# A change to a kernel

A Trainium2 kernel in raw Bass. Each change is traced through the code before it is run; then its result is given, and at the end why.

## The inputs

From the reference program:

~~~python
kernel_name = 'mk_adaln_d2_jaxref_r8_61f287'
~~~

The reference program's inputs, by name, type and shape:

~~~text
L0_attn_hidden_states: float32 [4, 256, 256]
L0_attn_Wz: float32 [256, 4096]
L0_attn_Wx: float32 [256, 4096]
L0_attn_WB: float32 [256, 1024]
L0_attn_WC: float32 [256, 1024]
L0_attn_Wdt: float32 [256, 64]
L0_attn_conv_w: float32 [6144, 4]
L0_attn_conv_b: float32 [6144]
L0_attn_dt_bias: float32 [64]
L0_attn_A_log: float32 [64]
L0_attn_D: float32 [64]
L0_attn_norm_w: float32 [4096]
L0_attn_Wout: float32 [4096, 256]
L0_ffn_gate_w: float32 [16, 256]
L0_ffn_w_gate: float32 [16, 256, 176]
L0_ffn_w_up: float32 [16, 256, 176]
L0_ffn_w_down: float32 [16, 176, 256]
L0_ffn_ws_gate: float32 [256, 352]
L0_ffn_ws_up: float32 [256, 352]
L0_ffn_ws_down: float32 [352, 256]
L0_c: float32 [4, 256]
L0_wmod: float32 [256, 1536]
L1_attn_Wq: float32 [256, 256]
L1_attn_Wk: float32 [256, 256]
L1_attn_Wv: float32 [256, 256]
L1_attn_Wo: float32 [256, 256]
L1_ffn_router_w: float32 [16, 256]
L1_ffn_router_bias: float32 [16]
L1_ffn_expert_gate_w: float32 [16, 128, 256]
L1_ffn_expert_up_w: float32 [16, 128, 256]
L1_ffn_expert_down_w: float32 [16, 256, 128]
L1_ffn_shared_gate_w: float32 [128, 256]
L1_ffn_shared_up_w: float32 [128, 256]
L1_ffn_shared_down_w: float32 [256, 128]
L1_c: float32 [4, 256]
L1_wmod: float32 [256, 1536]
~~~

## The kernel

This version passes the check below. Parts that the changes do not touch are left out, as marked.

~~~python
from contextlib import ExitStack
import concourse.bass as bass
from concourse import mybir
F32 = mybir.dt.float32
F32R = mybir.dt.float32r
U32 = mybir.dt.uint32
ALU = mybir.AluOpType
ACT = mybir.ActivationFunctionType
AX = mybir.AxisListType.X
P = 128
B, S, D = 4, 256, 256
NT = B * S // P
KD = D // P
# ... lines 14 to 19 left out
E0, I0, CAP, IT = 16, 176, 128, 88
IS = 352
NIS = IS // IT
E1, F1, K1 = 16, 128, 4
# ... lines 24 to 33 left out
def build(nc, A, out):
    with ExitStack() as ctx:
# ... lines 36 to 39 left out
        bank = [ctx.enter_context(nc.psum_tensor(f"bank{i}", [P, 512], F32)) for i in range(8)]
        const = sb("const", [P, C_ALL])
        ident = const[:, C_ID:C_ID + P]
        tri_gt = const[:, C_GT:C_GT + P]
        tri_le = const[:, C_LE:C_LE + P]
        ones = const[:, C_ONE:C_ONE + P]
        causal3 = const[:, C_LE:C_LE + 3 * P]
        tri_lt = const[:, C_LT:C_LT + P]
        neg_mask = const[:, C_NEG:C_NEG + P]
        iota = const[:, C_IOTA:C_IOTA + P]
# ... lines 50 to 52 left out
        hT_hi = sb("hT_hi", [P, KD, NT * P], F32R)
        hT_lo = sb("hT_lo", [P, KD, NT * P], F32R)
# ... lines 55 to 62 left out
        y_acc = sb("y_acc", [P, NT, D])
# ... lines 64 to 68 left out
            def take(*shape, parts=P):
                n = 1
                for s in shape:
                    n *= s
                assert at[0] + n <= size, at[0] + n
                v = arena[0:parts, at[0]:at[0] + n]
                at[0] += n
                if len(shape) == 1:
                    return v
                names = "abcd"[:len(shape)]
                return v.rearrange("p (" + " ".join(names) + ") -> p " + " ".join(names),
                                   **{c: s for c, s in zip(names, shape)})
# ... lines 81 to 85 left out
        norm_tr = sem("norm_tr")
        norm_hi = sem("norm_hi")
        norm_hT = sem("norm_hT")
# ... lines 89 to 108 left out
        def norm_pool(pool, n):
            pool.wait_ge(ld_ss, 16 * (n + 1))
            for t in range(NT):
                pool.wait_ge(norm_chain, n * NC + 2 * NT + 3 + t + 1)
                nc.gpsimd.tensor_tensor(h[:, t, :], h[:, t, :], mod[:, t // 2, 0:D], ALU.add).then_inc(norm_h, 1)
        def norm_dve_lo(dve, n, banks):
            for j in range(NT // 2):
                dve.wait_ge(norm_hi, n * NT // 2 + j + 1)
                cols = slice(2 * j * P, (2 * j + 2) * P)
                nc.vector.tensor_tensor(hT_lo[:, :, cols], banks[j % 2][:, :].rearrange("p (k t) -> p k t", k=KD),
                                        hT_hi[:, :, cols].bitcast(F32), ALU.subtract).then_inc(norm_hT, 1)
        def norm_act(act, n):
            act.wait_ge(norm_chain, n * NC + 2 * NT + 1)
            nc.scalar.activation(std[:, :], std[:, :], ACT.Sqrt).then_inc(norm_std, 1)
            act.wait_ge(norm_chain, n * NC + 2 * NT + 3)
            for t in range(NT):
                nc.scalar.activation(h[:, t, :], x[:, t, :], ACT.Identity, bias=nmr[:, t:t + 1],
                                     scale=rstd[:, t:t + 1]).then_inc(norm_x, 1)
        def norm_pe(pe, n, banks):
            for j in range(NT // 2):
                pe.wait_ge(norm_h, n * NT + 2 * j + 2)
                if j >= 2:
                    pe.wait_ge(norm_hT, n * NT // 2 + j - 1)
                for k in range(KD):
                    for q in range(2):
                        last = nc.tensor.transpose(banks[j % 2][:, (2 * k + q) * P:(2 * k + q + 1) * P],
                                                   h[:, 2 * j + q, k * P:(k + 1) * P], ident)
                last.then_inc(norm_tr, 1)
        def norm_act_copy(act, n, banks):
            for j in range(NT // 2):
                act.wait_ge(norm_tr, n * NT // 2 + j + 1)
                nc.scalar.copy(hT_hi[:, :, 2 * j * P:(2 * j + 2) * P],
                               banks[j % 2][:, :].rearrange("p (k t) -> p k t", k=KD)).then_inc(norm_hi, 1)
        def mm3(out, left, right, first, last):
            nc.tensor.matmul(out, left[0], right[0], start=first, stop=False)
            nc.tensor.matmul(out, left[0], right[1], start=False, stop=False)
            return nc.tensor.matmul(out, left[1], right[0], start=False, stop=last)
# ... lines 146 to 154 left out
        take = carver()
# ... lines 156 to 234 left out
        def mod_final(dve, layer):
# ... lines 236 to 254 left out
        with nc.Block() as block:
# ... lines 256 to 303 left out
            def _(pe):
# ... lines 305 to 332 left out
                for t in range(NT):
                    for k in range(KD):
                        ts = slice(t * P, (t + 1) * P)
# ... lines 336 to 347 left out
            def _(dve):
# ... lines 349 to 351 left out
                nc.vector.memset(y_acc[:, :, :], 0.0)
# ... lines 353 to 358 left out
                    norm_stats(0, t)
                mod_final(dve, 0)
                norm_dve(dve, 0)
# ... lines 362 to 368 stand in the diff
                                        bc(dt_bias.unsqueeze(1), [P, NT, HEADS]), ALU.add).then_inc(dt_chain, 1)
                dve.wait_ge(dt_chain, 1)
                nc.vector.scalar_tensor_tensor(out=tmp[1], in0=tmp[0], scalar=-1.0, in1=tmp[0],
# ... lines 372 to 374 left out
                nc.vector.tensor_scalar(tmp[3], tmp[1], 2.0, None, ALU.add).then_inc(dt_chain, 1)
# ... lines 376 to 394 left out
                nc.vector.scalar_tensor_tensor(out=dtf, in0=tmp[6], scalar=2.0, in1=tmp[2],
                                               op0=ALU.mult, op1=ALU.add).then_inc(dt_chain, 1)
# ... lines 397 to 401 left out
                nc.vector.tensor_copy(la_r[:, :, :], la[:, 0]).then_inc(dve_setup, 1)
                dve.wait_ge(dve_setup, 2)
                nc.vector.tensor_tensor(la[:, 1], la[:, 0], la_r[:, :, :].bitcast(F32), ALU.subtract).then_inc(dve_setup, 1)
# ... lines 405 to 410 stand in the diff
        q = {n: sem("m_" + n) for n in names}
        (pe_conv, act_tap, dve_chain, dve_conv, act_xc, pe_gate, act_sg, pe_g, dve_gm, pe_xt, act_xt, pool_xd,
         pool_xe, pool_r, pe_l, act_e, dve_m, pe_y, dve_y, pe_off, dve_off, dve_g, pool_g, pe_eft, act_eft, act_law, act_sq,
         pe_out, dve_out, pool_w) = (q[n] for n in names)
        P0, P1, W0, W1, TB, Y0, Y1, OB = bank
        STEPS = GROUPS * B
# ... lines 417 to 425 left out
        with nc.Block() as block:
# ... lines 427 to 435 left out
            def _(pe):
                def project(i, k_):
# ... lines 438 to 445 left out
                    tok = slice(b * S, (b + 1) * S)
# ... lines 447 to 503 left out
                for i in range(STEPS):
                    more = i + 1 < STEPS
# ... lines 506 to 553 left out
            def _(act):
# ... lines 555 to 563 left out
                def silu(i, p_):
                    act.wait_ge(dve_conv, 3 * i + p_ + 1)
                    if i >= 2 and p_ == 0:
                        act.wait_ge(pe_xt, 2 * (i - 1))
                        act.wait_ge(dve_y, XT * (i - 1))
                    nc.scalar.activation(xc[:, i % 2, 2 * p_:2 * p_ + 2, :], acc[:, p_], ACT.Silu).then_inc(act_xc, 1)
# ... lines 570 to 600 left out
                for i in range(STEPS):
                    more = i + 1 < STEPS
# ... lines 603 to 686 left out
            def _(dve):
# ... lines 688 to 733 left out
                for i in range(STEPS):
                    more = i + 1 < STEPS
# ... lines 736 to 761 left out
        take = carver()
        wg = take(2, 4, KD, I0)
        wu = take(2, 4, KD, I0)
        wd = take(2, 4, 2, D, parts=IT)
        wsg = take(KD, IS)
        wsu = take(KD, IS)
        wsd = take(NIS, D, parts=IT)
        gate_raw = take(D, parts=E0)
        back_t = take(2, 4, P)
        back = take(4, NT * P)
        sh_a = back[0:IT].rearrange("p e (a n) -> p (e a) n", a=2)[:, 0:NIS, :]
        xe_t = take(KD, 4 * P)
        silu_g = take(2, 2 * P, parts=IT)
        act_t = take(2, 2, P, parts=IT)
        oe = take(4, D)
        sh_s = take(2, 512, parts=IT)
        small = [take(NT, E0) for _ in range(9)]
# ... lines 779 to 783 left out
        slot = takeh(NT, 4, P)
        h_r = takeh(2, NT, D)
        wsg_r = takeh(2, KD, IS)
        wsu_r = takeh(2, KD, IS)
        gate_t = takeh(2, KD, E0)
# ... lines 789 to 801 stand in the diff
            for t in range(NT):
                nc.vector.max(m8[:, t, :], scores[:, t, :]).then_inc(chain, 1)
            for t in range(NT):
# ... lines 805 to 819 left out
        with nc.Block() as block:
            @block.sync
            def _(sp):
# ... lines 823 to 827 left out
                for eq in range(NQ):
# ... lines 829 to 833 left out
                    if eq >= 2:
                        sp.wait_ge(pe_dn, 4 * (eq - 1))
                    e4, r_ = slice(4 * eq, 4 * eq + 4), eq % 2
                    sp.dma_start(wg[:, r_], A["L0_ffn_w_gate"][e4].rearrange("e (k p) i -> p e k i", p=P)).then_inc(ld_wu[r_], 16)
                    sp.dma_start(wu[:, r_], A["L0_ffn_w_up"][e4].rearrange("e (k p) i -> p e k i", p=P)).then_inc(ld_wu[r_], 16)
                    sp.dma_start(wd[:, r_], A["L0_ffn_w_down"][e4].rearrange("e (j p) n -> p e j n", p=IT)).then_inc(ld_wu[r_], 16)
            @block.tensor
            def _(pe):
                pe.wait_ge(ld_gate, 16)
                for k in range(KD):
# ... lines 844 to 893 stand in the diff
                        for t in range(NT):
                            pe.wait_ge(dve_p, NT * eq + t + 1)
                            for s_ in range(2):
                                last = nc.tensor.matmul(bank[k][:, :], h_r[:, s_, t, k * P:(k + 1) * P],
# ... lines 898 to 952 stand in the diff
                nc.scalar.activation(rms_std, rms_std, ACT.Sqrt).then_inc(act_ms, 1)
                act.wait_ge(ld_sh, 48)
                nc.scalar.copy(wsg_r[:, 0], wsg).then_inc(act_sh, 1)
                nc.scalar.copy(wsu_r[:, 0], wsu).then_inc(act_sh, 1)
# ... lines 957 to 1015 stand in the diff
            def _(dve):
                nc.vector.tensor_reduce(rms_std, ss[:, :, :], AX, ALU.add).then_inc(dve_ms, 1)
                dve.wait_ge(dve_ms, 1)
                nc.vector.tensor_scalar(rms_std, rms_std, 1.0 / INTER, EPS, ALU.mult, ALU.add).then_inc(dve_ms, 1)
# ... lines 1020 to 1022 left out
                for t in range(NT):
                    nc.vector.scalar_tensor_tensor(out=y_acc[:, t, :], in0=y_acc[:, t, :], scalar=rms[:, t:t + 1],
# ... lines 1025 to 1028 left out
                    norm_stats(1, t)
                norm_dve(dve, 1)
                dve.wait_ge(act_gw, 1)
# ... lines 1032 to 1038 stand in the diff
                dve.wait_ge(pe_lg, 1)
                nc.vector.tensor_reduce(r_mx, lg, AX, ALU.max).then_inc(dve_rt, 1)
                dve.wait_ge(dve_rt, 1)
                nc.vector.tensor_tensor(shift, lg, bc(r_mx.unsqueeze(2), [P, NT, E0]), ALU.subtract).then_inc(dve_rt, 1)
                dve.wait_ge(act_ex, 1)
                nc.vector.tensor_reduce(r_sum, ex, AX, ALU.add).then_inc(dve_rt, 1)
                dve.wait_ge(dve_rt, 3)
                nc.vector.reciprocal(r_rec, r_sum).then_inc(dve_rt, 1)
                dve.wait_ge(dve_rt, 4)
                nc.vector.tensor_tensor(prob, ex, bc(r_rec.unsqueeze(2), [P, NT, E0]), ALU.mult).then_inc(dve_rt, 1)
                dve.wait_ge(dve_rt, 5)
# ... lines 1050 to 1065 stand in the diff
                nc.vector.tensor_scalar(qtmp, pos, CAP - 1.0, 1.0, ALU.min, ALU.add).then_inc(dve_rt, 1)
                dve.wait_ge(dve_rt, n + 2)
                nc.vector.tensor_scalar(posd, posd, -1.0, None, ALU.add).then_inc(dve_rt, 1)
                nc.vector.tensor_tensor(qpos, qtmp, sel, ALU.mult).then_inc(dve_rt, 1)
# ... lines 1070 to 1092 stand in the diff
                        if n >= 2:
                            dve.wait_ge(pe_dn, n - 1)
# ... lines 1095 to 1107 stand in the diff
        wide = take(2048)
        takeh = carver(halves, HALVES)
        w_t = takeh(4, 2, KD, D)
# ... lines 1111 to 1141 left out
        g_ = {n: sem("a_" + n) for n in names}
# ... lines 1143 to 1146 left out
        with nc.Block() as block:
# ... lines 1148 to 1161 left out
            def _(pe):
# ... lines 1163 to 1183 left out
                for t in range(NT):
# ... lines 1185 to 1187 left out
                    ts = slice(t * P, (t + 1) * P)
# ... lines 1189 to 1316 left out
            def _(dve):
# ... lines 1318 to 1368 left out
                for u in range(len(units)):
# ... lines 1370 to 1376 left out
                    if units[u][2][-1] == 3:
# ... lines 1378 to 1398 left out
                        nc.vector.tensor_tensor(x[:, t, :], x[:, t, :], otmp, ALU.add).then_inc(dve_x, 1)
        take = carver()
        r_raw = take(D, parts=E1)
        bias_row = take(E1)
        assert take(1).offset % ARENA <= 8000
        takeh = carver(halves, HALVES)
        r_t = takeh(2, KD, E1)
        gu_t = takeh(2, 2, 4, F1)
# ... lines 1407 to 1422 stand in the diff
            @block.sync
            def _(sp):
                load_gate(sp, 3)
                sp.dma_start(r_raw, A["L1_ffn_router_w"]).then_inc(ld_r, 16)
                sp.dma_start(bias_row, A["L1_ffn_router_bias"].partition_broadcast(P)).then_inc(ld_r, 16)
                load_experts(sp, 0, EARLY)
                ov = out.rearrange("b (c p) d -> p (b c) d", p=P)
                for t in range(NT):
                    sp.wait_ge(dve_x1, t + 1)
                    sp.dma_start(ov[:, t, :], x[:, t, :]).then_inc(st_out, 16)
                sp.wait_ge(st_out, 16 * NT)
            @block.tensor
            def _(pe):
                pe.wait_ge(ld_r, 32)
# ... lines 1437 to 1452 stand in the diff
                    e = order[n]
                    pe.wait_ge(ld_w1, late_all if e < EARLY else early)
                    if n:
                        pe.wait_ge(dve_wg, n)
                        pe.wait_ge(act_wd, n)
                    for s_ in range(2):
                        for k in range(KD):
                            last = nc.tensor.transpose(bank[0][:, (2 * s_ + k) * P:(2 * s_ + k + 1) * P],
                                                       w1_raw[:, e, s_, k * P:(k + 1) * P], ident)
                    last.then_inc(pe_wg, 1)
# ... lines 1463 to 1465 left out
                def up(n, th):
                    u = 2 * n + th
                    pe.wait_ge(dve_wg, n + 1)
                    if u >= 2:
                        pe.wait_ge(dve_a1, u - 1)
                    if u == 1:
                        pe.wait_ge(act_sc, 1)
                    for s_, bk in ((0, bank[2 + th]), (1, bank[4 + th])):
                        for k in range(KD):
                            tok = slice(th * 512, (th + 1) * 512)
                            last = mm3(bk[:, :], (gu_t[:, n % 2, 0, 2 * s_ + k, :], gu_t[:, n % 2, 1, 2 * s_ + k, :]),
                                       (hT_hi[:, k, tok], hT_lo[:, k, tok]), k == 0, k == KD - 1)
                    last.then_inc(pe_up1, 1)
                def down(n, th):
                    u = 2 * n + th
                    pe.wait_ge(dve_a1, u + 1)
                    pe.wait_ge(act_wd, n + 1)
                    for pr in range(2):
                        v = 2 * u + pr
                        if v >= 2:
                            w = v - 2
                            pe.wait_ge(*((act_y1, w + 1) if w < 4 else (dve_y1, 2 * (w - 4) + 2)))
                        for q_ in range(2):
                            last = nc.tensor.matmul(bank[6 + pr][:, q_ * D:(q_ + 1) * D],
                                                    a_sb[:, th, (2 * pr + q_) * P:(2 * pr + q_ + 1) * P], dn_t[:, n % 2, :],
# ... lines 1491 to 1496 stand in the diff
                    if n + 1 < NE:
                        weights(n + 1)
                    down(n, 0)
                    if n + 1 < NE:
                        up(n + 1, 0)
                    down(n, 1)
                    if n + 1 < NE:
                        up(n + 1, 1)
            @block.gpsimd
            def _(pool):
# ... lines 1507 to 1518 stand in the diff
                        act.wait_ge(pe_up1, 2 * (n - 1))
                    nc.scalar.copy(gu_t[:, n % 2, 0].rearrange("p a b -> p (a b)"), bank[0][:, :]).then_inc(act_wg, 1)
                    act.wait_ge(pe_wd, n + 1)
                    if n >= 2:
# ... lines 1523 to 1528 stand in the diff
                        act.wait_ge(pe_up1, u + 1)
                        if u >= 2:
                            act.wait_ge(dve_a1, u - 1)
                        nc.scalar.activation(s_sb[:, th], bank[2 + th][:, :], ACT.Silu).then_inc(act_s1, 1)
                        if th == 0 and n + 1 < NE:
                            weights(n + 1)
                    if n == 0:
                        for v in range(4):
                            act.wait_ge(pe_dn1, v + 1)
                            nc.scalar.copy(y_acc[:, 2 * v:2 * v + 2, :],
                                           bank[6 + v % 2][:, :].rearrange("p (a b) -> p a b", a=2)).then_inc(act_y1, 1)
            @block.vector
            def _(dve):
# ... lines 1542 to 1552 stand in the diff
                        dve.wait_ge(pe_up1, 2 * (n - 1))
                    nc.vector.tensor_tensor(gu_t[:, n % 2, 1].rearrange("p a b -> p (a b)"), bank[0][:, :],
                                            gu_t[:, n % 2, 0].rearrange("p a b -> p (a b)").bitcast(F32),
                                            ALU.subtract).then_inc(dve_wg, 1)
                def product(u):
                    th = u % 2
                    dve.wait_ge(act_s1, u + 1)
                    if u >= 2:
                        dve.wait_ge(pe_dn1, 2 * (u - 1))
                    nc.vector.tensor_tensor(a_sb[:, th], bank[4 + th][:, :], s_sb[:, th], ALU.mult).then_inc(dve_a1, 1)
                def sums(u):
                    n, th = u // 2, u % 2
# ... lines 1565 to 1641 left out
def kernel(**inputs):
# ... lines 1643 to 1653 left out
    aps["const"] = nc.dram_tensor("const_in", arrays["const_in"].shape, F32, kind="ExternalInput").ap()
# ... lines 1655 to 1659 left out
~~~

## The check

Each version is built for the chip and then run in the instruction-level simulator with its race detector on. The run must end, and the outputs must be finite and agree with the reference within bounds. A version can fail by a data race, a semaphore race, a deadlock, NaN or inf, wrong values, a read of memory that it has not written, or a refusal by the build. The simulator fills memory that was never written with NaN and refuses most reads of bytes that still belong to an earlier tile. The race detector takes semaphore waits and drains, with what follows from them, as order. Queue order serves between TensorE's matmuls and transposes, except in the row-tile case below; on another engine it does not order a compute instruction's write after an earlier compute instruction's read, whatever the distance. It also counts as data races, when nothing orders them, two engines on one PSUM bank and 32-partition quadrant, reads included; two matmuls from different row tiles of one tiling mode into one bank and quadrant; and two Pool instructions in which different Q7 cores both read or both write the same 16 partitions, the cores being counted from each operand's start partition. A wait on an engine's compute instruction covers its earlier compute instructions. Most reads of SBUF or PSUM bytes last written under another tensor's name are refused, padding included.

## Change 1, to the kernel above

~~~diff
--- before.py
+++ after.py
@@ -362,7 +362,6 @@
                 dve.wait_ge(act_wdt, 1)
                 nc.vector.tensor_tensor(wdt_r[:, 1], wdt, wdt_r[:, 0].bitcast(F32), ALU.subtract).then_inc(dve_wdt, 1)
                 norm_dve_lo(dve, 0, bank[0:2])
-                mod_final(dve, 1)
                 dve.wait_ge(pe_dt, 1)
                 v3 = [t_.rearrange("p (t n) -> p t n", t=NT) for t_ in tmp]
                 nc.vector.tensor_tensor(v3[0], bank[4][:, :].rearrange("p (t n) -> p t n", t=NT),
@@ -405,6 +404,7 @@
                 dve.wait_ge(act_ef, 1)
                 nc.vector.tensor_tensor(dte, ef, dt.rearrange("p (b c) n -> p b c n", c=2)[:, :, 0, :],
                                         ALU.mult).then_inc(dve_setup, 1)
+                mod_final(dve, 1)
         names = ("pe_conv act_tap dve_chain dve_conv act_xc pe_gate act_sg pe_g dve_gm pe_xt act_xt pool_xd "
                  "pool_xe pool_r pe_l act_e dve_m pe_y dve_y pe_off dve_off dve_g pool_g pe_ef act_ef act_law act_sq "
                  "pe_out dve_out pool_w").split()
@@ -789,13 +789,15 @@
         ld_wu = [sem("ld_wu_even"), sem("ld_wu_odd")]
         act_sh, pool_sh, act_h, pool_h, dve_gw = (sem(n) for n in (
             "act_sh", "pool_sh", "act_h", "pool_h", "dve_gw"))
+        lg_t = back_t.rearrange("p r e c -> p (r e c)")[0:E0, :]
+        cum = take(NT - 1, E0)
         pool_res = sem("pool_res")
         names = ("ld_gate ld_sh dve_ms act_ms dve_res pe_gw act_gw pe_lg dve_rt act_ex dve_sel pe_pos "
-                 "dve_pos pe_sg act_sg dve_sa pe_sd act_sy dve_p dve_q pe_disp act_xe pe_q act_qt pe_up act_s dve_a "
+                 "dve_pos pe_lgt act_lgt dve_cum pe_sg act_sg dve_sa pe_sd act_sy dve_p dve_q pe_disp act_xe pe_q act_qt pe_up act_s dve_a "
                  "pe_dn act_oe pe_comb dve_y").split()
         f = {n: sem("f_" + n) for n in names}
         (ld_gate, ld_sh, dve_ms, act_ms, dve_res, pe_gw, act_gw, pe_lg, dve_rt, act_ex, dve_sel, pe_pos,
-         dve_pos, pe_sg, act_sg, dve_sa, pe_sd, act_sy, dve_p, dve_q, pe_disp, act_xe, pe_q, act_qt, pe_up, act_s,
+         dve_pos, pe_lgt, act_lgt, dve_cum, pe_sg, act_sg, dve_sa, pe_sd, act_sy, dve_p, dve_q, pe_disp, act_xe, pe_q, act_qt, pe_up, act_s,
          dve_a, pe_dn, act_oe, pe_comb, dve_y) = (f[n] for n in names)
         NQ = E0 // 4
         def topk_select(dve, scores, k, chain, n0, eq, sel, m8, i8, i8f):
@@ -844,50 +846,58 @@
                     last = nc.tensor.transpose(bank[4][:, k * E0:(k + 1) * E0], gate_raw[:, k * P:(k + 1) * P],
                                                ident[0:E0, 0:E0])
                 last.then_inc(pe_gw, 1)
-                norm_pe(pe, 1, bank[0:2])
+                norm_pe(pe, 1, bank[6:8])
+                pe.wait_ge(pool_sh, 2)
+                def shared_up(u):
+                    th, j = u // NIS, u % NIS
+                    pe.wait_ge(norm_hT, NT // 2 + (NT // 4) * (th + 1))
+                    if u >= 2:
+                        pe.wait_ge(dve_sa, u - 1)
+                    tok, ij = slice(th * 512, (th + 1) * 512), slice(j * IT, (j + 1) * IT)
+                    for w, bk in ((wsg_r, bank[u % 2]), (wsu_r, bank[2 + u % 2])):
+                        for k in range(KD):
+                            last = mm3(bk[0:IT, :], (w[:, 0, k, ij], w[:, 1, k, ij]),
+                                       (hT_hi[:, k, tok], hT_lo[:, k, tok]), k == 0, k == KD - 1)
+                    last.then_inc(pe_sg, 1)
+                def shared_down(u):
+                    pe.wait_ge(dve_sa, NIS * (u // 4 + 1))
+                    if u >= 2:
+                        pe.wait_ge(act_sy, u - 1)
+                    for j in range(NIS):
+                        last = nc.tensor.matmul(bank[6 + u % 2][:, 0:D], sh_a[:, j, u % 4 * P:(u % 4 + 1) * P], wsd[:, j, :],
+                                                start=j == 0, stop=j == NIS - 1)
+                    last.then_inc(pe_sd, 1)
+                for u in range(NIS):
+                    shared_up(u)
                 pe.wait_ge(dve_gw, 1)
                 pe.wait_ge(norm_hT, 2 * NT // 2)
+                for th in range(2):
+                    tok = slice(th * 512, (th + 1) * 512)
+                    for k in range(KD):
+                        last = mm3(bank[4 + th][0:E0, :], (gate_t[:, 0, k, :], gate_t[:, 1, k, :]),
+                                   (hT_hi[:, k, tok], hT_lo[:, k, tok]), k == 0, k == KD - 1)
+                    last.then_inc(pe_lgt, 1)
+                shared_down(0)
+                shared_down(1)
+                pe.wait_ge(act_lgt, 2)
                 for t in range(NT):
-                    for k in range(KD):
-                        ts = slice(t * P, (t + 1) * P)
-                        last = mm3(bank[5][:, t * E0:(t + 1) * E0], (hT_hi[:, k, ts], hT_lo[:, k, ts]),
-                                   (gate_t[:, 0, k, :], gate_t[:, 1, k, :]), k == 0, k == KD - 1)
+                    last = nc.tensor.transpose(bank[5][:, t * E0:(t + 1) * E0], lg_t[:, t * P:(t + 1) * P],
+                                               ident[0:E0, 0:E0])
                 last.then_inc(pe_lg, 1)
-                pe.wait_ge(pool_sh, 2)
-                pe.wait_ge(ld_sh, 48)
-                for th in range(2):
-                    for j in range(NIS):
-                        u = NIS * th + j
-                        if u >= 2:
-                            pe.wait_ge(dve_sa, u - 1)
-                        tok, ij = slice(th * 512, (th + 1) * 512), slice(j * IT, (j + 1) * IT)
-                        for w, bk in ((wsg_r, bank[u % 2]), (wsu_r, bank[2 + u % 2])):
-                            for k in range(KD):
-                                last = mm3(bk[0:IT, :], (w[:, 0, k, ij], w[:, 1, k, ij]),
-                                           (hT_hi[:, k, tok], hT_lo[:, k, tok]), k == 0, k == KD - 1)
-                        last.then_inc(pe_sg, 1)
-                    for t in range(4):
-                        u = 4 * th + t
-                        pe.wait_ge(dve_sa, NIS * (th + 1))
-                        if u >= 2:
-                            pe.wait_ge(act_sy, u - 1)
-                        for j in range(NIS):
-                            last = nc.tensor.matmul(bank[6 + u % 2][:, 0:D], sh_a[:, j, t * P:(t + 1) * P], wsd[:, j, :],
-                                                    start=j == 0, stop=j == NIS - 1)
-                        last.then_inc(pe_sd, 1)
-                pe.wait_ge(dve_sel, 1)
+                shared_down(2)
+                shared_down(3)
+                shared_up(NIS)
+                shared_up(NIS + 1)
+                pe.wait_ge(dve_sel, 2)
                 sel = small[4]
-                for t in range(NT):
-                    for s_ in range(t):
-                        nc.tensor.matmul(bank[5][:, P + t * E0:P + (t + 1) * E0], ones, sel[:, s_, :],
-                                         start=s_ == 0, stop=False)
-                    last = nc.tensor.matmul(bank[5][:, P + t * E0:P + (t + 1) * E0], tri_lt, sel[:, t, :],
-                                            start=t == 0, stop=True)
-                last.then_inc(pe_pos, 1)
-                pe.wait_ge(dve_sa, 2 * NIS)
-                pe.wait_ge(act_sy, 2 * 4)
-                pe.wait_ge(pool_h, 1)
-                for eq in range(NQ):
+                pos = bank[5][:, P:2 * P]
+                nc.tensor.matmul(pos, tri_lt, sel.rearrange("p t e -> p (t e)"), start=True, stop=False)
+                nc.tensor.matmul(pos[:, E0:], ones, cum.rearrange("p t e -> p (t e)"), start=False, stop=True).then_inc(pe_pos, 1)
+                for u in range(NIS + 2, 2 * NIS):
+                    shared_up(u)
+                for u in range(4, 8):
+                    shared_down(u)
+                def dispatch(eq):
                     for k in range(KD):
                         if eq:
                             pe.wait_ge(act_xe, 2 * eq)
@@ -898,55 +908,69 @@
                                                         slot[:, t].rearrange("p e c -> p (e c)"),
                                                         start=t + s_ == 0, stop=t == NT - 1 and s_ == 1)
                         last.then_inc(pe_disp, 1)
-                    for t in range(NT):
-                        u = NT * eq + t
-                        pe.wait_ge(dve_q, u + 1)
-                        if t >= 2:
-                            pe.wait_ge(act_qt, u - 1)
-                        elif eq:
-                            pe.wait_ge(dve_y, NT * eq - 1 + t)
-                        for e in range(4):
-                            last = nc.tensor.transpose(bank[2 + t % 2][:, e * P:(e + 1) * P], back_t[:, t % 2, e, :], ident)
-                        last.then_inc(pe_q, 1)
-                    def up(e):
-                        n = 4 * eq + e
-                        pe.wait_ge(act_xe, 2 * (eq + 1))
-                        pe.wait_ge(ld_wu[eq % 2], 48 * (eq // 2 + 1))
-                        if n >= 2:
-                            pe.wait_ge(dve_a, n - 1)
-                        if n == 1:
-                            pe.wait_ge(dve_pos, 1)
-                        for w, o in ((wg, 0), (wu, 2)):
-                            for j in range(2):
-                                for k in range(KD):
-                                    last = nc.tensor.matmul(bank[4 + n % 2][0:IT, (o + j) * P:(o + j + 1) * P],
-                                                            w[:, eq % 2, e, k, j * IT:(j + 1) * IT],
-                                                            xe_t[:, k, e * P:(e + 1) * P], start=k == 0, stop=k == KD - 1)
-                        last.then_inc(pe_up, 1)
-                    def down(e):
-                        n = 4 * eq + e
-                        pe.wait_ge(dve_a, n + 1)
-                        if n >= 2:
-                            pe.wait_ge(act_oe, n - 1)
+                def turn_back(u):
+                    pe.wait_ge(dve_q, u + 1)
+                    if u >= 2:
+                        pe.wait_ge(act_qt, u - 1)
+                    for e in range(4):
+                        last = nc.tensor.transpose(bank[2 + u % 2][:, e * P:(e + 1) * P], back_t[:, u % 2, e, :], ident)
+                    last.then_inc(pe_q, 1)
+                def up(n):
+                    eq, e = n // 4, n % 4
+                    pe.wait_ge(act_xe, 2 * (eq + 1))
+                    pe.wait_ge(ld_wu[eq % 2], 48 * (eq // 2 + 1))
+                    if n >= 2:
+                        pe.wait_ge(dve_a, n - 1)
+                    if n == 1:
+                        pe.wait_ge(dve_pos, 1)
+                    for w, o in ((wg, 0), (wu, 2)):
                         for j in range(2):
-                            last = nc.tensor.matmul(bank[6 + n % 2][:, 0:D], act_t[:, n % 2, j, :], wd[:, eq % 2, e, j, :],
-                                                    start=j == 0, stop=j == 1)
-                        last.then_inc(pe_dn, 1)
-                    up(0)
+                            for k in range(KD):
+                                last = nc.tensor.matmul(bank[4 + n % 2][0:IT, (o + j) * P:(o + j + 1) * P],
+                                                        w[:, eq % 2, e, k, j * IT:(j + 1) * IT],
+                                                        xe_t[:, k, e * P:(e + 1) * P], start=k == 0, stop=k == KD - 1)
+                    last.then_inc(pe_up, 1)
+                def down(n):
+                    eq, e = n // 4, n % 4
+                    pe.wait_ge(dve_a, n + 1)
+                    if e >= 2:
+                        pe.wait_ge(act_oe, n - 1)
+                    elif eq:
+                        pe.wait_ge(dve_y, NT * eq - 1 + e)
+                    for j in range(2):
+                        last = nc.tensor.matmul(bank[6 + n % 2][:, 0:D], act_t[:, n % 2, j, :], wd[:, eq % 2, e, j, :],
+                                                start=j == 0, stop=j == 1)
+                    last.then_inc(pe_dn, 1)
+                def combine(u):
+                    eq, t = u // NT, u % NT
+                    pe.wait_ge(act_oe, 4 * (eq + 1))
+                    pe.wait_ge(act_qt, u + 1)
+                    if t >= 2:
+                        pe.wait_ge(dve_y, u - 1)
                     for e in range(4):
-                        if e < 3:
-                            up(e + 1)
-                        down(e)
-                    for t in range(NT):
-                        u = NT * eq + t
-                        pe.wait_ge(act_oe, 4 * (eq + 1))
-                        pe.wait_ge(act_qt, NT * (eq + 1))
-                        if t >= 2:
-                            pe.wait_ge(dve_y, u - 1)
-                        for e in range(4):
-                            last = nc.tensor.matmul(bank[2 + t % 2][:, 0:D], back[:, e, t * P:(t + 1) * P], oe[:, e, :],
-                                                    start=e == 0, stop=e == 3)
-                        last.then_inc(pe_comb, 1)
+                        last = nc.tensor.matmul(bank[6 + t % 2][:, 0:D], back[:, e, t * P:(t + 1) * P], oe[:, e, :],
+                                                start=e == 0, stop=e == 3)
+                    last.then_inc(pe_comb, 1)
+                pe.wait_ge(dve_sa, 2 * NIS)
+                pe.wait_ge(act_sy, 2 * 4)
+                pe.wait_ge(pool_h, 1)
+                dispatch(0)
+                for u in range(NT):
+                    turn_back(u)
+                up(0)
+                for eq in range(NQ):
+                    for n in range(4 * eq, 4 * eq + 4):
+                        if n % 4 < 3:
+                            up(n + 1)
+                        down(n)
+                    if eq + 1 < NQ:
+                        dispatch(eq + 1)
+                    for u in range(NT * eq, NT * (eq + 1)):
+                        combine(u)
+                        if eq + 1 < NQ:
+                            turn_back(u + NT)
+                    if eq + 1 < NQ:
+                        up(4 * eq + 4)
             @block.scalar
             def _(act):
                 act.wait_ge(dve_ms, 2)
@@ -957,59 +981,75 @@
                 act.wait_ge(pe_gw, 1)
                 nc.scalar.copy(gate_t[:, 0].rearrange("p k e -> p (k e)"), bank[4][:, 0:KD * E0]).then_inc(act_gw, 1)
                 norm_act(act, 1)
-                norm_act_copy(act, 1, bank[0:2])
+                norm_act_copy(act, 1, bank[6:8])
+                def shared_silu(u):
+                    act.wait_ge(pe_sg, u + 1)
+                    if u >= 2:
+                        act.wait_ge(dve_sa, u - 1)
+                    nc.scalar.activation(sh_s[:, u % 2], bank[u % 2][0:IT, :], ACT.Silu).then_inc(act_sg, 1)
+                def shared_y(u):
+                    act.wait_ge(pe_sd, u + 1)
+                    nc.scalar.copy(y_acc[:, u, :], bank[6 + u % 2][:, 0:D]).then_inc(act_sy, 1)
+                for u in range(NIS):
+                    shared_silu(u)
+                for th in range(2):
+                    act.wait_ge(pe_lgt, th + 1)
+                    nc.scalar.copy(lg_t[:, th * 512:(th + 1) * 512], bank[4 + th][0:E0, :]).then_inc(act_lgt, 1)
+                for u in range(4):
+                    shared_y(u)
                 act.wait_ge(dve_rt, 2)
                 nc.scalar.activation(small[1], small[0], ACT.Exp).then_inc(act_ex, 1)
+                for u in range(NIS, 2 * NIS):
+                    shared_silu(u)
                 nc.scalar.copy(h_r[:, 0], h[:, :, :]).then_inc(act_h, 1)
-                for th in range(2):
-                    for j in range(NIS):
-                        u = NIS * th + j
-                        act.wait_ge(pe_sg, u + 1)
-                        if u >= 2:
-                            act.wait_ge(dve_sa, u - 1)
-                        nc.scalar.activation(sh_s[:, u % 2], bank[u % 2][0:IT, :], ACT.Silu).then_inc(act_sg, 1)
-                    for t in range(4):
-                        u = 4 * th + t
-                        act.wait_ge(pe_sd, u + 1)
-                        nc.scalar.copy(y_acc[:, u, :], bank[6 + u % 2][:, 0:D]).then_inc(act_sy, 1)
-                for eq in range(NQ):
+                for u in range(4, 8):
+                    shared_y(u)
+                def slots_in(eq):
                     for k in range(KD):
                         act.wait_ge(pe_disp, 2 * eq + k + 1)
                         if eq:
                             act.wait_ge(pe_up, 4 * eq)
                         nc.scalar.copy(xe_t[:, k], bank[k][:, :]).then_inc(act_xe, 1)
-                    for t in range(NT):
-                        u = NT * eq + t
-                        act.wait_ge(pe_q, u + 1)
-                        if eq:
-                            act.wait_ge(pe_comb, NT * eq)
-                        else:
-                            act.wait_ge(pe_sd, 2 * 4)
-                        nc.scalar.copy(back[:, :, t * P:(t + 1) * P],
-                                       bank[2 + t % 2][:, :].rearrange("p (e c) -> p e c", e=4)).then_inc(act_qt, 1)
-                    def silu(e):
-                        n = 4 * eq + e
-                        act.wait_ge(pe_up, n + 1)
-                        if n >= 2:
-                            act.wait_ge(dve_a, n - 1)
-                        nc.scalar.activation(silu_g[:, n % 2], bank[4 + n % 2][0:IT, 0:2 * P], ACT.Silu).then_inc(act_s, 1)
-                    silu(0)
+                def back_copy(u):
+                    t = u % NT
+                    act.wait_ge(pe_q, u + 1)
+                    if u >= NT:
+                        act.wait_ge(pe_comb, u - NT + 1)
+                    else:
+                        act.wait_ge(pe_sd, 2 * 4)
+                    nc.scalar.copy(back[:, :, t * P:(t + 1) * P],
+                                   bank[2 + t % 2][:, :].rearrange("p (e c) -> p e c", e=4)).then_inc(act_qt, 1)
+                def silu(n):
+                    act.wait_ge(pe_up, n + 1)
+                    if n >= 2:
+                        act.wait_ge(dve_a, n - 1)
+                    nc.scalar.activation(silu_g[:, n % 2], bank[4 + n % 2][0:IT, 0:2 * P], ACT.Silu).then_inc(act_s, 1)
+                slots_in(0)
+                for u in range(NT):
+                    back_copy(u)
+                silu(0)
+                for eq in range(NQ):
                     for e in range(4):
                         if e < 3:
-                            silu(e + 1)
+                            silu(4 * eq + e + 1)
                         act.wait_ge(pe_dn, 4 * eq + e + 1)
                         if eq:
                             act.wait_ge(pe_comb, NT * eq)
                         nc.scalar.copy(oe[:, e, :], bank[6 + e % 2][:, 0:D]).then_inc(act_oe, 1)
+                    if eq + 1 < NQ:
+                        slots_in(eq + 1)
+                        for u in range(NT * (eq + 1), NT * (eq + 2)):
+                            back_copy(u)
+                        silu(4 * eq + 4)
             @block.gpsimd
             def _(pool):
                 for t in range(NT):
                     pool.wait_ge(dve_res, t + 1)
                     nc.gpsimd.tensor_tensor(x[:, t, :], x[:, t, :], y_acc[:, t, :], ALU.add).then_inc(pool_res, 1)
-                norm_pool(pool, 1)
                 for i_, (w, wr) in enumerate(((wsg, wsg_r), (wsu, wsu_r))):
                     pool.wait_ge(act_sh, i_ + 1)
                     nc.gpsimd.tensor_tensor(wr[:, 1], w, wr[:, 0].bitcast(F32), ALU.subtract).then_inc(pool_sh, 1)
+                norm_pool(pool, 1)
                 pool.wait_ge(act_h, 1)
                 nc.gpsimd.tensor_tensor(h_r[:, 1], h[:, :, :], h_r[:, 0].bitcast(F32), ALU.subtract).then_inc(pool_h, 1)
             @block.vector
@@ -1032,7 +1072,15 @@
                 nc.vector.tensor_tensor(gate_t[:, 1].rearrange("p k e -> p (k e)"), bank[4][:, 0:KD * E0],
                                         gate_t[:, 0].rearrange("p k e -> p (k e)").bitcast(F32),
                                         ALU.subtract).then_inc(dve_gw, 1)
-                norm_dve_lo(dve, 1, bank[0:2])
+                norm_dve_lo(dve, 1, bank[6:8])
+                def shared(u):
+                    dve.wait_ge(act_sg, u + 1)
+                    if u >= NIS:
+                        dve.wait_ge(pe_sd, 4)
+                    nc.vector.tensor_tensor(sh_a[:, u % NIS, :], bank[2 + u % 2][0:IT, :], sh_s[:, u % 2],
+                                            ALU.mult).then_inc(dve_sa, 1)
+                for u in range(NIS):
+                    shared(u)
                 lg = bank[5][:, 0:P].rearrange("p (t e) -> p t e", t=NT)
                 pos = bank[5][:, P:2 * P].rearrange("p (t e) -> p t e", t=NT)
                 shift, ex, prob, eqv, sel, wt, posd, qpos, qtmp = small
@@ -1050,16 +1098,13 @@
                 n = topk_select(dve, prob, 2, dve_rt, 5, eqv, sel, m8, i8, i8f)
                 dve.wait_ge(dve_rt, n)
                 nc.vector.tensor_tensor(wt, prob, sel, ALU.mult).then_inc(dve_sel, 1)
-                def shared(th):
-                    for j in range(NIS):
-                        u = NIS * th + j
-                        dve.wait_ge(act_sg, u + 1)
-                        if th:
-                            dve.wait_ge(pe_sd, 4)
-                        nc.vector.tensor_tensor(sh_a[:, j, :], bank[2 + u % 2][0:IT, :], sh_s[:, u % 2],
-                                                ALU.mult).then_inc(dve_sa, 1)
-                shared(0)
-                shared(1)
+                nc.vector.tensor_copy(cum[:, 0, :], sel[:, 0, :]).then_inc(dve_cum, 1)
+                for t in range(1, NT - 1):
+                    dve.wait_ge(dve_cum, t)
+                    nc.vector.tensor_tensor(cum[:, t, :], cum[:, t - 1, :], sel[:, t, :],
+                                            ALU.add).then_inc(dve_cum if t < NT - 2 else dve_sel, 1)
+                for u in range(NIS, 2 * NIS):
+                    shared(u)
                 dve.wait_ge(pe_pos, 1)
                 nc.vector.scalar_tensor_tensor(out=posd, in0=pos, scalar=1.0, in1=sel, op0=ALU.add,
                                                op1=ALU.mult).then_inc(dve_rt, 1)
@@ -1070,23 +1115,29 @@
                 dve.wait_ge(dve_rt, n + 4)
                 nc.vector.tensor_scalar(qpos, qpos, -1.0, None, ALU.add).then_inc(dve_pos, 1)
                 dve.wait_ge(dve_pos, 1)
-                for eq in range(NQ):
+                def slots(eq, t):
                     if eq:
                         dve.wait_ge(pe_disp, 2 * eq)
-                    for t in range(NT):
-                        for e in range(4):
-                            last = nc.vector.tensor_scalar(slot[:, t, e, :], iota, posd[:, t, 4 * eq + e:4 * eq + e + 1],
-                                                           None, ALU.is_equal)
-                        last.then_inc(dve_p, 1)
-                    for t in range(NT):
-                        u = NT * eq + t
-                        if u >= 2:
-                            dve.wait_ge(pe_q, u - 1)
-                        for e in range(4):
-                            last = nc.vector.tensor_scalar(back_t[:, t % 2, e, :], iota,
-                                                           qpos[:, t, 4 * eq + e:4 * eq + e + 1],
-                                                           wt[:, t, 4 * eq + e:4 * eq + e + 1], ALU.is_equal, ALU.mult)
-                        last.then_inc(dve_q, 1)
+                    for e in range(4):
+                        last = nc.vector.tensor_scalar(slot[:, t, e, :], iota, posd[:, t, 4 * eq + e:4 * eq + e + 1],
+                                                       None, ALU.is_equal)
+                    last.then_inc(dve_p, 1)
+                def slots_back(u):
+                    eq, t = u // NT, u % NT
+                    if u >= 2:
+                        dve.wait_ge(pe_q, u - 1)
+                    for e in range(4):
+                        last = nc.vector.tensor_scalar(back_t[:, t % 2, e, :], iota,
+                                                       qpos[:, t, 4 * eq + e:4 * eq + e + 1],
+                                                       wt[:, t, 4 * eq + e:4 * eq + e + 1], ALU.is_equal, ALU.mult)
+                    last.then_inc(dve_q, 1)
+                for t in range(NT):
+                    slots(0, t)
+                for t in range(NT):
+                    slots_back(t)
+                dve.wait_ge(act_sy, 2 * 4)
+                for eq in range(NQ):
+                    more = eq + 1 < NQ
                     for e in range(4):
                         n = 4 * eq + e
                         dve.wait_ge(act_s, n + 1)
@@ -1095,13 +1146,19 @@
                         nc.vector.tensor_tensor(act_t[:, n % 2].rearrange("p j c -> p (j c)"),
                                                 bank[4 + n % 2][0:IT, 2 * P:4 * P], silu_g[:, n % 2],
                                                 ALU.mult).then_inc(dve_a, 1)
-                    dve.wait_ge(act_sy, 2 * 4)
+                        if more:
+                            slots(eq + 1, 2 * e)
+                            slots(eq + 1, 2 * e + 1)
+                    if more:
+                        slots_back(NT * (eq + 1))
                     for t in range(NT):
                         u = NT * eq + t
+                        if more and t + 1 < NT:
+                            slots_back(u + NT + 1)
                         dve.wait_ge(pe_comb, u + 1)
                         if eq:
                             dve.wait_ge(dve_y, u - NT + 1)
-                        nc.vector.tensor_tensor(y_acc[:, t, :], bank[2 + t % 2][:, 0:D], y_acc[:, t, :],
+                        nc.vector.tensor_tensor(y_acc[:, t, :], bank[6 + t % 2][:, 0:D], y_acc[:, t, :],
                                                 ALU.add).then_inc(dve_y, 1)
         take = carver()
         w_raw = take(4, 2, D)
@@ -1407,16 +1464,17 @@
         dn_t = take(2, D)
         s_sb = take(2, 512)
         a_sb = take(2, 512)
+        lg1_t = s_sb.rearrange("p a b -> p (a b)")[0:E1, :]
         sc1, ch1, eq1, sel1, w1, comb = (take(NT, E1) for _ in range(6))
         s1, rc1 = take(NT), take(NT)
         m8 = take(NT, 8)
         i8 = take(NT, 8).bitcast(U32)
         i8f = take(NT, 8)
-        names = ("ld_r pe_rt act_rt pe_lg act_sc dve_rt dve_comb pe_wg act_wg pe_wd act_wd pe_up act_s dve_a pe_dn "
-                 "out_a out_d dve_fin dve_x ld_out dve_r dve_wg").split()
+        names = ("ld_r act_sc dve_rt dve_comb pe_wg act_wg pe_wd act_wd pe_up act_s dve_a pe_dn "
+                 "out_a out_d dve_fin dve_x ld_out dve_wg").split()
         g_ = {n: sem("e_" + n) for n in names}
-        (ld_r, pe_rt, act_rt, pe_lg1, act_sc, dve_rt1, dve_comb1, pe_wg, act_wg, pe_wd, act_wd, pe_up1, act_s1, dve_a1,
-         pe_dn1, act_y1, dve_y1, dve_fin, dve_x1, st_out, dve_r, dve_wg) = (g_[n] for n in names)
+        (ld_r, act_sc, dve_rt1, dve_comb1, pe_wg, act_wg, pe_wd, act_wd, pe_up1, act_s1, dve_a1,
+         pe_dn1, act_y1, dve_y1, dve_fin, dve_x1, st_out, dve_wg) = (g_[n] for n in names)
         order = [E1] + list(range(EARLY, E1)) + list(range(EARLY))
         NE = len(order)
         with nc.Block() as block:
@@ -1437,16 +1495,22 @@
                 for k in range(KD):
                     last = nc.tensor.transpose(bank[4][:, k * E1:(k + 1) * E1], r_raw[:, k * P:(k + 1) * P],
                                                ident[0:E1, 0:E1])
-                last.then_inc(pe_rt, 1)
-                norm_pe(pe, 3, bank[0:2])
-                pe.wait_ge(dve_r, 1)
-                pe.wait_ge(norm_hT, 4 * NT // 2)
-                for t in range(NT):
-                    for k in range(KD):
-                        ts = slice(t * P, (t + 1) * P)
-                        last = mm3(bank[5][:, t * E1:(t + 1) * E1], (hT_hi[:, k, ts], hT_lo[:, k, ts]),
-                                   (r_t[:, 0, k, :], r_t[:, 1, k, :]), k == 0, k == KD - 1)
-                last.then_inc(pe_lg1, 1)
+                last.then_inc(pe_gw, 1)
+                def logits():
+                    pe.wait_ge(dve_gw, 2)
+                    for th in range(2):
+                        pe.wait_ge(norm_hT, 3 * NT // 2 + (NT // 4) * (th + 1))
+                        tok = slice(th * 512, (th + 1) * 512)
+                        for k in range(KD):
+                            last = mm3(bank[6 + th][0:E1, :], (r_t[:, 0, k, :], r_t[:, 1, k, :]),
+                                       (hT_hi[:, k, tok], hT_lo[:, k, tok]), k == 0, k == KD - 1)
+                        last.then_inc(pe_lgt, 1)
+                def turn_logits():
+                    pe.wait_ge(act_lgt, 4)
+                    for t in range(NT):
+                        last = nc.tensor.transpose(bank[5][:, t * E1:(t + 1) * E1], lg1_t[:, t * P:(t + 1) * P],
+                                                   ident[0:E1, 0:E1])
+                    last.then_inc(pe_lg, 1)
                 early = 16 * (3 + 2 + E1 - EARLY)
                 late_all = early + 16 * (2 + EARLY)
                 def weights(n):
@@ -1491,6 +1555,9 @@
                                                     start=True, stop=True)
                         last.then_inc(pe_dn1, 1)
                 weights(0)
+                norm_pe(pe, 3, bank[2:4])
+                logits()
+                turn_logits()
                 up(0, 0)
                 up(0, 1)
                 for n in range(NE):
@@ -1507,12 +1574,8 @@
                 norm_pool(pool, 3)
             @block.scalar
             def _(act):
-                act.wait_ge(pe_rt, 1)
-                nc.scalar.copy(r_t[:, 0].rearrange("p k e -> p (k e)"), bank[4][:, 0:KD * E1]).then_inc(act_rt, 1)
-                norm_act(act, 3)
-                norm_act_copy(act, 3, bank[0:2])
-                act.wait_ge(pe_lg1, 1)
-                nc.scalar.activation(sc1.rearrange("p t e -> p (t e)"), bank[5][:, 0:P], ACT.Sigmoid).then_inc(act_sc, 1)
+                act.wait_ge(pe_gw, 2)
+                nc.scalar.copy(r_t[:, 0].rearrange("p k e -> p (k e)"), bank[4][:, 0:KD * E1]).then_inc(act_gw, 1)
                 def weights(n):
                     act.wait_ge(pe_wg, n + 1)
                     if n >= 2:
@@ -1523,6 +1586,13 @@
                         act.wait_ge(pe_dn1, 4 * (n - 1))
                     nc.scalar.copy(dn_t[:, n % 2], bank[1][:, 0:D]).then_inc(act_wd, 1)
                 weights(0)
+                norm_act(act, 3)
+                norm_act_copy(act, 3, bank[2:4])
+                for th in range(2):
+                    act.wait_ge(pe_lgt, 3 + th)
+                    nc.scalar.copy(lg1_t[:, th * 512:(th + 1) * 512], bank[6 + th][0:E1, :]).then_inc(act_lgt, 1)
+                act.wait_ge(pe_lg, 2)
+                nc.scalar.activation(sc1.rearrange("p t e -> p (t e)"), bank[5][:, 0:P], ACT.Sigmoid).then_inc(act_sc, 1)
                 for n in range(NE):
                     for th in range(2):
                         u = 2 * n + th
@@ -1542,11 +1612,11 @@
                 for t in range(NT):
                     norm_stats(3, t)
                 norm_dve(dve, 3)
-                dve.wait_ge(act_rt, 1)
+                dve.wait_ge(act_gw, 2)
                 nc.vector.tensor_tensor(r_t[:, 1].rearrange("p k e -> p (k e)"), bank[4][:, 0:KD * E1],
                                         r_t[:, 0].rearrange("p k e -> p (k e)").bitcast(F32),
-                                        ALU.subtract).then_inc(dve_r, 1)
-                norm_dve_lo(dve, 3, bank[0:2])
+                                        ALU.subtract).then_inc(dve_gw, 1)
+                norm_dve_lo(dve, 3, bank[2:4])
                 def weights_lo(n):
                     dve.wait_ge(act_wg, n + 1)
                     if n >= 2:
~~~

### Trace

Step 1, the hunks in order.
- `mod_final(dve, 1)` moves to the end of that block's DVE stream.
- New `lg_t` (view of `back_t`), `cum` (7×16 floats), semaphores `pe_lgt`, `act_lgt`, `dve_cum`.
- FFN PE stream: norm 1 on banks 6, 7; shared expert split around the router; logits transposed through banks 4, 5; positions by two matmuls; combine moves from banks 2, 3 to 6, 7, interleaved with `turn_back`.
- ACT, Pool and DVE streams reordered to match.
- Last block: `lg1_t` (view of `s_sb`), norm 3 on banks 2, 3, logits on 6, 7, `weights(0)` first; `pe_gw`, `act_gw`, `dve_gw`, `pe_lgt`, `act_lgt`, `pe_lg` reused; four semaphores dropped.

Step 2, `mod_final`. Its body (lines 236 to 254) is left out, as are most PE lines of that block. Later on the DVE queue is safe for norm 0, whose `norm_dve_lo` already finished. Whether a bank or another engine depends on it earlier cannot be seen. This stays open.

Step 3, names and counts. The first tuple gains three names at the same position as its string. The last has 18 names and 18 targets. Reused counts: `pe_gw` 1 then 2, `act_gw` 1 then 2, `dve_gw` 1 then 2, `pe_lg` 1 then 2, `pe_lgt` 1, 2 then 3, 4, `act_lgt` 2 then 4. Each has one incrementing engine. The tuple at lines 1143 to 1146 is left out; a rebinding there cannot be seen.

Step 4, norm 1. PE writes banks 6, 7, 6, 7 for j = 0..3; j = 2 waits `norm_hT` 5, j = 3 waits 6, so DVE has read the older contents. DVE reads after `norm_hi`, so ACT and DVE do not meet in a bank. `shared_up(0)` waits 4+2 = 6: j = 0, 1, exactly tokens 0..511. `shared_up(4)` waits 8. `shared_down(0)` enters bank 6 after `norm_hT` 8. The dropped `ld_sh` wait follows from ACT's `ld_sh` 48, then `act_sh`, `pool_sh` 2, which PE waits on. Pool doing `pool_sh` before `norm_pool` needs only `act_sh`, issued by ACT before `norm_act`; no cycle.

Step 5, logits. Operands are `gate_t` [128,16] stationary and `hT` [128,512] moving, both F32R, output [16,512], one bank. Bank 4's gate transposes were read before `dve_gw` 1. ACT copies bank 4 on `pe_lgt` 1 and bank 5 on 2. The transposes into bank 5 wait `act_lgt` 2. `lg_t` is 16 partitions by 2·4·128 = 1024 floats, fully written by the two copies under the same arena tensor. Does `slots_back(0)` overwrite it early? DVE has already waited `pe_lg` 1, which follows the transposes. That hazard is ordered.

Step 6, positions. `cum[0]` = `sel[0]`; t = 1 waits `dve_cum` 1; t = 6 waits 6, made by slots 0..5, then raises `dve_sel` to 2 after `wt` raised it to 1. PE waits 2. The first matmul clears bank 5's bits and writes columns 128..255; the second adds `cum` (112 columns) to 144..255, so tile t gets the tiles before it. The Trainium skill's PSUM page says a matmul without the first flag adds where bits are set; they are set there. `lg` data was consumed earlier by DVE, ordered through `dve_sel`. The stop flag missing on 16 columns has no effect on hardware by that page.

Step 7, shared expert progress. ACT: silu 0..3, logits copies, y 0..3, Exp, silu 4..7, `h_r`, y 4..7. PE: up 0..3, logits, down 0, 1, transposes, down 2, 3, up 4, 5, positions, up 6, 7, down 4..7. Up 4 waits `dve_sa` 3 and up 5 waits 4, both met by the first half. Up 6 waits 5: DVE makes it after `dve_sel`, needing only `act_sg` 5. DVE u ≥ 4 waits `pe_sd` 4 before reusing `sh_a`. Down u waits `act_sy` u−1 for its bank. It progresses, and `y_acc` is written by ACT long after Pool's residual read, which `pool_sh` covers.

Step 8, expert banks. `dispatch(0)` enters banks 0, 1 after `dve_sa` 8. `turn_back(u)` uses 2+u%2 after `act_qt` u−1. `combine(0)` enters bank 6 after `act_oe` 4, `combine(1)` bank 7 likewise, and `combine(2)` waits `dve_y` 1. `down(4)` waits `dve_y` 7: u = 6 was the last in bank 6. `down(5)` waits 8, u = 7 in bank 7. `down(6)` waits `act_oe` 5, the read of n = 4. The final quarter gives `down(12)` 23 (u = 22) and `down(13)` 24. The counts match.

Step 9, expert SBUF buffers. `slots(1, t)` waits `pe_disp` 2, so `dispatch(0)` has read `slot`. `slots_in(1)` waits `pe_up` 4 before `xe_t`. `back_copy(8)` waits `pe_comb` 1, the reader of `back` tile 0; `back_copy(15)` waits 8. For u < 8 the wait is `pe_sd` 8, which frees `sh_a`. `oe` waits all combines of the last quarter. `slots_back(u)` waits `pe_q` u−1, two transposes back.

Step 10, can the interleaving stall? DVE: `slots_back(8)`, then `slots_back(9)` needing `pe_q` 8, already made, then `pe_comb` 1. PE: `combine(0)`, `turn_back(8)` with `dve_q` 9. DVE at t = 1 needs `pe_q` 9, then `turn_back(9)` uses `dve_q` 10, issued earlier. At t = 2 DVE issues 11 after `pe_q` 10; `combine(2)` needs `dve_y` 1, done. `turn_back(10)` needs `dve_q` 11 (t = 1) and `act_qt` 9 from `back_copy(8)`, whose ACT predecessors `slots_in(1)` need `dispatch(1)`, placed before the combines. At t = 6 slot 15 is made, and `turn_back(15)` follows. No trip waits on itself.

Step 11, last block. `weights(0)` fills banks 0, 1, which norm 3 no longer touches; its load wait is the old `early`, now reached sooner, and the competing late DMAs had no printed dependence on the norm before either. ACT's `weights(0)` waits only for PE's. `up(0,0)` overwrites bank 2 after `logits` waited `norm_hT` 12+4 = 16, and bank 4 after `dve_gw` 2. `up(0,1)` overwrites bank 5 after `act_sc` 1. Banks 6, 7 are free by `act_lgt` 4. ACT's first Silu into `s_sb` comes after its `pe_lg` 2 wait, so the transposes have read `lg1_t`. The DVE call of `weights_lo(0)` is left out.

Step 12, space. `cum` adds 448 bytes per partition; the arena's size is left out, so no total can be formed. Semaphores fall by one overall.

Step 13, weighing. No printed line gives a fault. The unseen `mod_final` move and possible rebinding remain. The riskiest new access is `combine` and `down` sharing banks 6 and 7, closed by `pe.wait_ge(dve_y, NT * eq - 1 + e)` and `pe.wait_ge(act_oe, 4 * (eq + 1))`. The forecast is that this version passes.

Verdict before the run: it passes the check (chance of passing: 84 in 100).

### Result

The version passed the check.

## Why change 1 passed

A near version failed with a data race:

~~~text
PsumBankConflict: PSUM bank conflict (core 0): PE WRITE(bank0) and the earlier Activation READ(bank0) both use PSUM bank 0, partitions 0-31, and nothing orders them: the earlier instruction is Activation instruction #707 and engine PE is only synchronized with Activation instructions through #706.
Prior Instruction I-11234 : ACT TensorCopy wait:S[norm_tr]>=7 out=[dt.float32r@hT_hi_set+512:[[2048, 128], [1024, 2], [1, 256]]] in=[dt.float32@bank0_set:[[512, 128], [1, 512]]]  update:S[norm_hi]++1
[cut]
~~~

From that version to this one (the hunks that bear on the fault; 7 others are left out):

~~~diff
--- before.py
+++ after.py
@@ -847,5 +847,5 @@
                                                ident[0:E0, 0:E0])
                 last.then_inc(pe_gw, 1)
-                norm_pe(pe, 1, bank[0:2])
+                norm_pe(pe, 1, bank[6:8])
                 pe.wait_ge(pool_sh, 2)
                 def shared_up(u):
@@ -981,5 +982,5 @@
                 nc.scalar.copy(gate_t[:, 0].rearrange("p k e -> p (k e)"), bank[4][:, 0:KD * E0]).then_inc(act_gw, 1)
                 norm_act(act, 1)
-                norm_act_copy(act, 1, bank[0:2])
+                norm_act_copy(act, 1, bank[6:8])
                 def shared_silu(u):
                     act.wait_ge(pe_sg, u + 1)
@@ -1072,5 +1073,5 @@
                                         gate_t[:, 0].rearrange("p k e -> p (k e)").bitcast(F32),
                                         ALU.subtract).then_inc(dve_gw, 1)
-                norm_dve_lo(dve, 1, bank[0:2])
+                norm_dve_lo(dve, 1, bank[6:8])
                 def shared(u):
                     dve.wait_ge(act_sg, u + 1)
~~~

The easiest place to break is the early start of `shared_up(0)`. It waits `norm_hT` NT//2 + (NT//4)·1 = 6, which covers norm-1 pieces j = 0 and 1 only. PE has already issued the transposes for j = 2 and 3, and their copies may still be running when `shared_up(0)` writes `bank[u % 2]` = bank 0.

`norm_pe(pe, 1, bank[6:8])`, with the matching `norm_act_copy` and `norm_dve_lo`, keeps those late reads in banks 6 and 7. `shared_up` uses only banks 0 to 3. Bank 6 is re-entered by `shared_down(0)` after `pe.wait_ge(norm_hT, 2 * NT // 2)` = 8, when all four pieces have been read.

The near version had `bank[0:2]` in all three calls. The Activation read in its message waits `norm_tr` >= 7 = 4 + 2 + 1, so it is norm 1, j = 2, and its output offset 512 = 2·2·128 agrees. `norm_hT` 6 orders PE only through the j = 1 copy, likely #706. The j = 2 copy is #707. The message does not name the PE instruction; it is likely the first matmul of `shared_up(0)`.

The deciding rule is one engine at a time per PSUM bank and 32-partition quadrant, unless ordered. It is stated by the message, and the PSUM skill page also gives it as a chip rule.

The trace in hindsight. The forecast was right. Step 4 comes nearest: it has norm 1 on banks 6 and 7, the wait of 6 with its cover of j = 0 and 1, and bank 6 re-entered after 8. It checks token coverage, but never asks whether `shared_up(0)` could meet the j = 2 read, so the real risk closes only by implication. Step 13 ranks banks 6 and 7 under `combine` and `down` as riskiest instead.

Step 7 is false in "needing only act_sg 5": `shared(4)` also waits `pe_sd` 4, as the same step later says. Its progress result stands.

Steps 2, 3, 11 and 12 leave doubts on left-out lines: the `mod_final` body, a rebinding, the `weights_lo(0)` call, the arena size. The pass settles these for the simulator and build only.

To carry over. When a consumer is started on a partial count of a ping-pong producer, check that the banks it writes are not those that the producer's remaining pieces still use, besides checking that its input data is covered.
